# State-space, mixture-of-experts and windowed-attention layers over sixteen resident sequences

A Trainium2 kernel in raw Bass, and a series of changes to it. Each change is traced through the code, then its result is given.

Sixteen sequences stay in SBUF as `X` while four phases run: a state-space layer, a top-2 mixture of eight experts, a second state-space layer and a six-layer windowed-attention transformer. Each phase opens its own `Block`, in which every engine runs its own instruction queue, and counting semaphores wrapped in `Steps` order the queues. The transformer treats its 96 layer-sequence pairs as items of a pipeline: in pass m, `passes()` gives A = m, R = m - 1, B = m - 2, Dn = m - 3 and C = m - 4, and F = m - 5 for the last layer. A is projected and rotated, R is normalised and transposed, B and Dn go through attention, C through the feed-forward block, and F through a final layernorm. The sync queue reloads weights at layer boundaries, makes shifted copies and stores the output.

## The inputs

The reference program's inputs, by name, type and shape:

~~~text
L0_attn_x: float32 [16, 256, 128]
L0_attn_W_in: float32 [256, 128]
L0_attn_b_in: float32 [256]
L0_attn_conv_w: float32 [256, 1, 4]
L0_attn_conv_b: float32 [256]
L0_attn_W_x: float32 [64, 256]
L0_attn_b_x: float32 [64]
L0_attn_W_dt: float32 [64, 256]
L0_attn_b_dt: float32 [64]
L0_attn_A_log: float32 [64]
L0_attn_D_mat: float32 [64, 256]
L0_attn_W_out: float32 [128, 256]
L0_attn_b_out: float32 [128]
L0_ffn_router_gate: float32 [8, 128]
L0_ffn_w_gate: float32 [8, 512, 128]
L0_ffn_router_up: float32 [8, 128]
L0_ffn_w_up: float32 [8, 512, 128]
L0_ffn_router_down: float32 [8, 512]
L0_ffn_w_down: float32 [8, 128, 512]
L1_attn_ln_gamma: float32 [128]
L1_attn_ln_beta: float32 [128]
L1_attn_W_in: float32 [512, 128]
L1_attn_conv_w: float32 [256, 1, 4]
L1_attn_conv_b: float32 [256]
L1_attn_W_out: float32 [128, 256]
L1_attn_A: float32 [16, 16]
L1_attn_Bm: float32 [16, 256]
L1_attn_Cm: float32 [16, 256]
L1_ffn_Wqkv: float32 [6, 128, 3072]
L1_ffn_q_scale: float32 [6, 64]
L1_ffn_k_scale: float32 [6, 64]
L1_ffn_Wo: float32 [6, 1024, 128]
L1_ffn_ln_g: float32 [6, 128]
L1_ffn_ln_b: float32 [6, 128]
L1_ffn_W1: float32 [6, 128, 682]
L1_ffn_b1: float32 [6, 682]
L1_ffn_W2: float32 [6, 341, 128]
L1_ffn_b2: float32 [6, 128]
~~~

## The kernel

This version passes the check below. Parts that the changes do not touch are left out, as marked.

~~~python
from contextlib import ExitStack
import numpy as np
import concourse.bass as bass
from concourse import mybir
F32 = mybir.dt.float32
BF16 = mybir.dt.bfloat16
I32 = mybir.dt.int32
U32 = mybir.dt.uint32
ALU = mybir.AluOpType
ACT = mybir.ActivationFunctionType
AX = mybir.AxisListType
NSEQ, L, D, P = 16, 256, 128, 128
T = L // P
DI = 256
CI = DI // P
TAPS = 4
S0, S1 = 64, 16
NE, FI = 8, 512
CF = FI // P
DEPTH, HEADS, HD, WIN = 6, 16, 64, 32
NW = L // WIN
NG = 4
KEYS = 2 * WIN
HALF = D // 2
HC = 3
EPS = 1e-5
ROUNDS = 3
VRS = 3 + 3 * ROUNDS
MAGIC = float(0x5F3759DF)
class Steps:
    def __init__(self, ctx, nc, name, steps):
        self.sem = ctx.enter_context(nc.semaphore(name))
# ... lines 33 to 40 left out
    def at(self, step, n, back=0):
        return n * self.per + (self.index[step] - back)
def later(n):
    return not isinstance(n, int) or n > 0
def each_sequence(eng, body):
    body(0)
    with eng.Fori(1, NSEQ) as s:
        body(s)
def at_rest(eng):
    eng.nop(nofuse=True)
def power_rsqrt(eng, st, y, var, half):
    eng.tensor_tensor(y, var, half, ALU.pow).then_inc(st.sem, 1)
def vector_rsqrt(v, st, n, step, y, var, h, t):
    def own(k):
        v.wait_ge(st.sem, st.at(step, n, VRS - k))
    own(0)
    v.tensor_scalar(y.bitcast(I32), var.bitcast(I32), 1, None, ALU.logical_shift_right).then_inc(st.sem, 1)
    v.tensor_scalar(h, var, -0.5, None, ALU.mult).then_inc(st.sem, 1)
    own(1)
    v.tensor_scalar(y.bitcast(I32), y.bitcast(I32), -1.0, MAGIC, ALU.mult, ALU.add).then_inc(st.sem, 1)
    for r in range(ROUNDS):
        own(3 + 3 * r)
# ... lines 63 to 67 left out
def layernorm_stats(v, st, n, src, stats, mv, step_in):
    for t in range(T):
        v.bn_stats(stats[:, t, :], src(t)).then_inc(st.sem, 1)
    v.wait_ge(st.sem, st.at(step_in + "bn", n))
    at_rest(v)
    for t in range(T):
        v.bn_aggr(mv[:, t, :], stats[:, t, :]).then_inc(st.sem, 1)
def program(nc, I, out):
    top = ExitStack()
    with top:
        X = top.enter_context(nc.sbuf_tensor("X", [P, NSEQ, T, D], F32))
        ident = top.enter_context(nc.sbuf_tensor("ident", [P, P], F32))
        ssm_phase(nc, I, X, ident)
        moe_phase(nc, I, X, ident)
        ssm2_phase(nc, I, X, ident)
        transformer_phase(nc, I, X, ident, out)
def tools(nc):
    ctx = ExitStack()
    def sb(name, shape, dt=F32):
        return ctx.enter_context(nc.sbuf_tensor(name, shape, dt))
    def ps(name, shape, dt=F32):
        return ctx.enter_context(nc.psum_tensor(name, shape, dt))
    return ctx, sb, ps
def ssm_phase(nc, I, X, ident):
    ctx, sb, ps = tools(nc)
    NP = NSEQ // 2
    GS = NSEQ // 2
    with ctx:
# ... lines 96 to 127 left out
        loaded = ctx.enter_context(nc.semaphore("a_loaded"))
        xl = [ctx.enter_context(nc.semaphore(f"a_xl{i}")) for i in range(4)]
        pset = ctx.enter_context(nc.semaphore("a_pset"))
        vset = ctx.enter_context(nc.semaphore("a_vset"))
        aset = ctx.enter_context(nc.semaphore("a_aset"))
        gset = ctx.enter_context(nc.semaphore("a_gset"))
        biased = ctx.enter_context(nc.semaphore("a_biased"))
# ... lines 135 to 142 left out
        LOADS = 12
        PREP = CI * (TAPS + 2)
        block = ctx.enter_context(nc.Block())
        @block.sync
        def _(e):
            e.dma_start(X[:, 0:4, :, :], I["x"][:, 0:4, :, :]).then_inc(xl[0], 16)
            for dst, src in [(ident[:, :], I["ident"]), (win[:, :, :], I["a_win"]), (wxd[:, :, :], I["a_wxd"]),
                             (cw[:, :, :], I["a_cw"]), (bias_in[:, :, :], I["a_bias_in"]),
                             (svec[0:S0, :], I["a_svec"]), (svec[S0:P, :], I["a_svec"]),
                             (dmt[:, :, :], I["a_dmt"]), (wot[:, :, :], I["a_wot"]),
                             (bout[:, :], I["a_bout"].to_broadcast([P, D])), (ind[:, :], I["ind"])]:
                e.dma_start(dst, src).then_inc(loaded, 16)
            for s in range(4, NSEQ, 4):
                e.dma_start(X[:, s:s + 4, :, :], I["x"][:, s:s + 4, :, :]).then_inc(xl[s // 4], 16)
        @block.gpsimd
        def _(e):
            for i in range(2):
                e.memset(xpad[i][:, :, 0:TAPS - 1], 0.0).then_inc(gset, 1)
            e.wait_ge(loaded, 16 * (LOADS - 1))
            for s in range(NSEQ):
                e.wait_ge(xl[s // 4], 16)
                e.tensor_tensor(res[:, s, :, :], X[:, s, :, :], bout[:, :].unsqueeze(1).to_broadcast([P, T, D]), ALU.add)\
                    .then_inc(biased, 1)
# ... lines 166 to 239 left out
        def _(e):
            e.preload_act_table_set("natural_log_exp_and_others")
            e.wait_ge(loaded, 16 * (LOADS - 1))
            e.activation(ealog[:, 0:1], svec[:, 2:3], ACT.Exp).then_inc(aset, 1)
            e.wait_ge(gset, 2)
            e.wait_ge(vset, PREP + 7)
            def padded(p):
                e.wait_ge(pt.sem, pt.at("xt", p))
                if p >= 2:
                    e.wait_ge(pu_.sem, pu_.at("u", p - 2))
                e.activation(xpad[p % 2][:, :, TAPS - 1:], px[p % 2][:, :, :], ACT.Copy).then_inc(xa.sem, 1)
            padded(0)
            for p in range(NP):
                i = p % 2
                if p + 1 < NP:
                    padded(p + 1)
                e.wait_ge(va.sem, va.at("pre", p))
                e.activation(pre[i][:, 1, :], pre[i][:, 0, :], ACT.Abs).then_inc(aa.sem, 1)
                e.wait_ge(aa.sem, aa.at("abs", p))
                e.activation(pre[i][:, 2, :], pre[i][:, 1, :], ACT.Exp, scale=-1.0).then_inc(aa.sem, 1)
                e.wait_ge(aa.sem, aa.at("exp", p))
                e.activation(pre[i][:, 3, :], pre[i][:, 2, :], ACT.Ln, bias=1.0).then_inc(aa.sem, 1)
                e.wait_ge(va.sem, va.at("dt", p))
                if p >= 2:
                    e.wait_ge(va.sem, va.at("scan", p - 2))
                e.activation(dA[i][:, :], pre[i][:, 0, :], ACT.Exp, scale=ealog[:, 1:2]).then_inc(aa.sem, 1)
# ... lines 266 to 320 left out
def moe_phase(nc, I, X, ident):
    ctx, sb, ps = tools(nc)
    with ctx:
        wg = sb("b_wg", [P, NE, FI])
        wu = sb("b_wu", [P, NE, FI])
        wd = sb("b_wd", [P, CF, NE * D])
        rgu = sb("b_rgu", [P, 2 * NE])
        rd = sb("b_rd", [P, CF, NE])
        iota = sb("b_iota", [P, NE])
        xT = sb("b_xT", [P, L])
        lg = sb("b_lg", [P, 3 * T, NE])
        mx = sb("b_mx", [P, 3 * T, 8])
        ix = sb("b_ix", [P, 3 * T, 8], U32)
        ixf = sb("b_ixf", [P, 3 * T, 8])
        df = sb("b_df", [P, 3 * T])
        ex = sb("b_ex", [P, 3 * T])
# ... lines 337 to 356 left out
        pdown = [pg, pd]
        loaded = ctx.enter_context(nc.semaphore("b_loaded"))
        route = "mx*{0} ix*{0} xf df sm p0 p1 oh*{0} o2*{0} cb"
        pr_ = Steps(ctx, nc, "b_pe_r", f"xt lg ct*{2 * NE}")
        vr = Steps(ctx, nc, "b_dve_r", "lc " + route.format(2 * T) + f" xc*{T * 2 * NE}")
        ar = Steps(ctx, nc, "b_act_r", f"xT ex ctc*{2 * NE}")
        pm_ = Steps(ctx, nc, "b_pe_m", "g*2 u ld d0 d1")
        vm = Steps(ctx, nc, "b_dve_m", "gu lc " + route.format(T) + f" acc0*{NE} acc1*{NE} bn*2 ag*2 ve nw*{VRS} out*2")
        am_ = Steps(ctx, nc, "b_act_m", "sig*2 ex")
        LOADS = 6
        block = ctx.enter_context(nc.Block())
        def passes(run, eng):
            for n in range(NSEQ + 1):
                run((n, n % 2) if n < NSEQ else None, (n - 1, (n - 1) % 2) if n else None)
        @block.sync
        def _(e):
            for dst, src in [(rgu[:, :], I["b_rgu"]), (iota[:, :], I["iota"]), (rd[:, :, :], I["b_rd"]),
                             (wg[:, :, :], I["b_wg"]), (wu[:, :, :], I["b_wu"]), (wd[:, :, :], I["b_wd"])]:
                e.dma_start(dst, src).then_inc(loaded, 16)
        @block.vector
        def _(e):
            e.wait_ge(loaded, 16 * LOADS)
            def top2(st, act, n, a, b):
                e.wait_ge(st.sem, st.at("lc", n))
                at_rest(e)
                for j in range(a, b):
# ... lines 383 to 403 left out
                e.wait_ge(st.sem, st.at("o2", n))
                e.tensor_tensor(cb[:, a:b, :], oh[:, a:b, :], o2[:, a:b, :], ALU.add).then_inc(st.sem, 1)
                e.wait_ge(st.sem, st.at("cb", n))
            def run(R, M):
                if R:
                    n, p = R
                    e.wait_ge(pr_.sem, pr_.at("lg", n))
                    e.tensor_copy(lg[:, 0:2 * T, :], pm[1][:, 0:2 * T * NE].rearrange("p (j n) -> p j n", n=NE))\
                        .then_inc(vr.sem, 1)
                    top2(vr, ar, n, 0, 2 * T)
                    for x in range(2 * NE):
                        for t in range(T):
                            j = 2 * t + x // NE
                            e.tensor_scalar(xc[:, t, x, :], X[:, n, t, :], cb[:, j, x % NE:x % NE + 1],
                                            None, ALU.mult).then_inc(vr.sem, 1)
                if M:
                    m, p = M
                    e.wait_ge(am_.sem, am_.at("sig", m))
                    e.wait_ge(pm_.sem, pm_.at("u", m))
                    e.tensor_tensor(it[:, :, :].rearrange("p c l -> p (c l)"), pu[:, :], sig[:, :], ALU.mult).then_inc(vm.sem, 1)
                    e.wait_ge(pm_.sem, pm_.at("ld", m))
                    e.tensor_copy(lg[:, 2 * T:3 * T, :], pm[1][:, 0:T * NE].rearrange("p (j n) -> p j n", n=NE))\
                        .then_inc(vm.sem, 1)
                    top2(vm, am_, m, 2 * T, 3 * T)
                    for t in range(T):
                        e.wait_ge(pm_.sem, pm_.at(f"d{t}", m))
                        for x in range(NE):
                            if x:
                                e.wait_ge(vm.sem, vm.at(f"acc{t}", m, NE - x))
                            e.scalar_tensor_tensor(acc[:, t, :], pdown[t][:, x * D:(x + 1) * D], cb[:, 2 * T + t, x:x + 1],
                                                   acc[:, t, :] if x else X[:, m, t, :],
                                                   ALU.mult, ALU.add).then_inc(vm.sem, 1)
                    e.wait_ge(vm.sem, vm.at("acc1", m))
                    layernorm_stats(e, vm, m, lambda t: acc[:, t, :], stats, mv, "")
                    e.wait_ge(vm.sem, vm.at("ag", m))
                    e.tensor_scalar(ve[:, :], mv[:, :, 1], EPS, None, ALU.add).then_inc(vm.sem, 1)
                    vector_rsqrt(e, vm, m, "nw", y[:, :], ve[:, :], h[:, :], tt[:, :])
                    e.wait_ge(vm.sem, vm.at("nw", m))
                    for t in range(T):
                        e.tensor_scalar(X[:, m, t, :], acc[:, t, :], mv[:, t, 0:1], y[:, t:t + 1], ALU.subtract, ALU.mult)\
                            .then_inc(vm.sem, 1)
            passes(run, e)
        @block.scalar
        def _(e):
            def run(R, M):
                if R:
                    n, p = R
                    e.wait_ge(pr_.sem, pr_.at("xt", n))
                    e.activation(xT[:, :], pm[0][:, 0:L], ACT.Copy).then_inc(ar.sem, 1)
                    e.wait_ge(vr.sem, vr.at("df", n))
                    e.activation(ex[:, 0:2 * T], df[:, 0:2 * T], ACT.Exp).then_inc(ar.sem, 1)
                if M:
                    m, q = M
                    for j in range(2):
                        e.wait_ge(pm_.sem, pm_.at("g", m, 1 - j))
                        if j == 0 and later(m):
                            e.wait_ge(vm.sem, vm.at("gu", m - 1))
                        e.activation(sig[:, j * 512:(j + 1) * 512], pg[:, j * 512:(j + 1) * 512], ACT.Silu).then_inc(am_.sem, 1)
                if R:
                    for x in range(2 * NE):
                        e.wait_ge(pr_.sem, pr_.at("ct", n, 2 * NE - 1 - x))
                        e.activation(xcT[p][:, x, :], pm[x % 2][:, 0:L], ACT.Copy).then_inc(ar.sem, 1)
                if M:
                    e.wait_ge(vm.sem, vm.at("df", m))
                    e.activation(ex[:, 2 * T:3 * T], df[:, 2 * T:3 * T], ACT.Exp).then_inc(am_.sem, 1)
            passes(run, e)
        @block.tensor
        def _(e):
            e.wait_ge(loaded, 16 * LOADS)
            def run(R, M):
                def r_xt():
                    if R:
                        n, p = R
                        if later(n):
                            e.wait_ge(ar.sem, ar.at("ctc", n - 1))
                        for t in range(T):
                            m = e.transpose(pm[0][:, t * P:(t + 1) * P], X[:, n, t, :], ident[:, :])
                        m.then_inc(pr_.sem, 1)
                def r_lg():
                    if R:
                        n, p = R
                        e.wait_ge(ar.sem, ar.at("xT", n))
                        if n >= 2:
                            e.wait_ge(vm.sem, vm.at("lc", n - 2))
                        for t in range(T):
                            m = e.matmul(pm[1][:, t * 2 * NE:(t + 1) * 2 * NE], xT[:, t * P:(t + 1) * P], rgu[:, :],
                                         start=True, stop=True)
                        m.then_inc(pr_.sem, 1)
                def r_ct(a, b):
                    if R:
                        n, p = R
                        for x in range(a, b):
                            e.wait_ge(vr.sem, vr.at("xc", n, T * (2 * NE - 1 - x)))
                            if x >= 2:
                                e.wait_ge(ar.sem, ar.at("ctc", n, 2 * NE + 1 - x))
# ... lines 499 to 501 left out
                def m_experts(r, a, b):
                    if M:
                        m, p = M
                        w, o = ((wg, pg), (wu, pu))[r]
                        if a == 0:
                            if r == 0:
                                e.wait_ge(ar.sem, ar.at("ctc", m))
                                if later(m):
                                    e.wait_ge(vm.sem, vm.at("acc0", m - 1))
                            elif later(m):
                                e.wait_ge(vm.sem, vm.at("gu", m - 1))
                        for j in range(a, b):
                            for x in range(NE):
# ... lines 515 to 555 left out
def ssm2_phase(nc, I, X, ident):
    ctx, sb, ps = tools(nc)
    NK = 8
    NQ = 8
    NB = 4
    with ctx:
# ... lines 562 to 591 left out
        loaded = ctx.enter_context(nc.semaphore("c_loaded"))
        vset = ctx.enter_context(nc.semaphore("c_vset"))
        bset = ctx.enter_context(nc.semaphore("c_bset"))
        power_v = ctx.enter_context(nc.semaphore("c_power_v"))
        power_p = ctx.enter_context(nc.semaphore("c_power_p"))
        gset = ctx.enter_context(nc.semaphore("c_gset"))
# ... lines 598 to 608 left out
        LOADS = 7 + 2 * NQ
        block = ctx.enter_context(nc.Block())
        @block.sync
        def _(e):
            for dst, src in [(winT[:, :], I["c_winT"]), (winu[:, :, :], I["c_winu"]), (bmT[:, :, :], I["c_bmT"]),
                             (cwb[:, :, :], I["c_cw"].to_broadcast([P, TAPS, DI])), (gb[:, :], I["c_gb"]),
                             (cvb[:, :], I["c_cvb"]), (wot[:, :, :], I["c_wot"])]:
                e.dma_start(dst, src).then_inc(loaded, 16)
            e.wait_ge(gset, 3)
            for q in range(NQ):
                e.dma_start(am[q * S1:(q + 1) * S1, 0, :, q * S1:(q + 1) * S1], I["c_am"]).then_inc(loaded, 16)
                e.dma_start(cm[q * S1:(q + 1) * S1, q, :], I["c_cm"]).then_inc(loaded, 16)
        @block.gpsimd
        def _(e):
            e.memset(am[:, 0, :, :], 0.0).then_inc(gset, 1)
            e.memset(cm[:, :, :], 0.0).then_inc(gset, 1)
            e.memset(bw[:, :], 0.0).then_inc(gset, 1)
            e.memset(xn[:, :, 0:TAPS - 1], 0.0).then_inc(gset, 1)
            for s in range(NSEQ):
                e.wait_ge(vk.sem, vk.at("kc", s))
                e.wait_ge(a2.sem, a2.at("sz", s))
                e.tensor_tensor(yT[s % 2][:, :, :], yT[s % 2][:, :, :], sz[s % 2][:, :, :], ALU.mult).then_inc(g2.sem, 1)
# ... lines 631 to 717 left out
        def _(e):
            e.wait_ge(loaded, 16 * LOADS)
            e.wait_ge(gset, 4)
            def shift(s):
                e.wait_ge(p1.sem, p1.at("xt", s))
                e.activation(xn[:, s, TAPS - 1:], px[:, 0:L], ACT.Identity, bias=gb[:, 1:2], scale=gb[:, 0:1]).then_inc(a1.sem, 1)
            def silu(s):
                e.wait_ge(p1.sem, p1.at("conv", s))
                for c in range(CI):
                    e.activation(sg[:, s, c, :], pc[s % 2][:, c, :], ACT.Silu, bias=cvb[:, c:c + 1]).then_inc(a1.sem, 1)
            for s in range(NSEQ):
                shift(s)
                silu(s)
            for s in range(NSEQ):
                e.wait_ge(p2.sem, p2.at("z", s))
                if s >= 2:
                    e.wait_ge(g2.sem, g2.at("ky", s - 2))
                e.activation(sz[s % 2][:, :, :], pz[:, :, :], ACT.Sigmoid).then_inc(a2.sem, 1)
# ... lines 736 to 782 left out
            def project(s):
                e.wait_ge(g2.sem, g2.at("ky", s))
                if s:
                    e.wait_ge(v2.sem, v2.at("res", s - 1))
                for t in range(T):
                    for c in range(CI):
                        m = e.matmul(po[:, t * P:(t + 1) * P], yT[s % 2][:, c, t * P:(t + 1) * P], wot[:, c, :], start=c == 0, stop=c == CI - 1)
                m.then_inc(p2.sem, 1)
# ... lines 791 to 807 left out
def transformer_phase(nc, I, X, ident, out):
    ctx, sb, ps = tools(nc)
    ORDER = [1, 3, 5, 7, 0, 2, 4, 6]
    N = HEADS * HD
    NP = DEPTH * NSEQ
    RING = 5
    with ctx:
        XT = sb("XT", [P, NSEQ, L])
# ... lines 816 to 838 left out
        V = [sb(f"V{i}", [P, T, 2, N]) for i in range(2)]
# ... lines 840 to 842 left out
        E = [sb(f"E{i}", [P, NW * KEYS]) for i in range(2)]
        PT = [sb(f"PT{i}", [P, NW * KEYS]) for i in range(2)]
# ... lines 845 to 864 left out
        def semaphore(name):
            return ctx.enter_context(nc.semaphore(name))
        const_l, mask_l = semaphore("const_l"), semaphore("mask_l")
        wqkv_l = [semaphore(f"w{k}_l") for k in "qkv"]
        wo_l, w1_l, w2_l = semaphore("wo_l"), semaphore("w1_l"), semaphore("w2_l")
        xs_l = [semaphore(f"xs_l{i}") for i in range(3)]
        ys_l = [semaphore(f"ys_l{i}") for i in range(2)]
        vs_l = [semaphore(f"vs_l{i}") for i in range(2)]
        v_set, g_set, v_tab, stored = semaphore("v_set"), semaphore("g_set"), semaphore("v_tab"), semaphore("stored")
        p_b2 = semaphore("pe_b2")
        p_in, a_in = Steps(ctx, nc, "pe_in", "xt"), Steps(ctx, nc, "act_in", "xt")
        p_q = Steps(ctx, nc, "pe_q", "q")
        a_sq = Steps(ctx, nc, "act_sq", "sq")
        v_rot = Steps(ctx, nc, "dve_rot", "cos sin")
        v_red = Steps(ctx, nc, "dve_red", "rd")
        v_nt = Steps(ctx, nc, "dve_nt", f"mn rs*{VRS}")
        g_add, g_rn = Steps(ctx, nc, "pool_add", "add"), Steps(ctx, nc, "pool_rn", "rn")
        p_tr, a_tr = Steps(ctx, nc, "pe_tr", "a b"), Steps(ctx, nc, "act_tr", "a b")
        p_v, a_v = Steps(ctx, nc, "pe_v", "a b"), Steps(ctx, nc, "act_v", "a b")
        p_s, v_s = Steps(ctx, nc, "pe_s", "s"), Steps(ctx, nc, "dve_s", "mx su")
        a_ex, v_r = Steps(ctx, nc, "act_ex", "ex"), Steps(ctx, nc, "dve_r", "sm rc")
        g_no, p_pt = Steps(ctx, nc, "pool_no", "no"), Steps(ctx, nc, "pe_pt", "pt")
# ... lines 887 to 895 left out
        GSET = 1 + 3 + 2 + 2 * 2
        block = ctx.enter_context(nc.Block())
        def passes():
            for m in range(NP + 5):
                yield [n if 0 <= n < NP else None for n in range(m, m - 5, -1)] + [m - 5 if m - 5 >= NP - NSEQ else None]
        def starts(n):
            return n % NSEQ == 0
        @block.sync
        def _(e):
            e.dma_start(E[0][:, :], I["mask"]).then_inc(mask_l, 16)
            e.dma_start(wqkv[0][:, :], I["wqkv"][0, :, 0:N]).then_inc(wqkv_l[0], 16)
            e.dma_start(tab[:, :, :], I["tab"].rearrange("p t k d -> p t (k d)")).then_inc(const_l, 16)
            e.dma_start(rows[:, :, :], I["rows"].rearrange("l o k d -> o l (k d)").to_broadcast([P, DEPTH, 4 * HD])).then_inc(const_l, 16)
# ... lines 909 to 919 left out
            def fetch_xs(n):
# ... lines 921 to 924 left out
                if n >= 3:
                    e.wait_ge(p_v.sem, p_v.at("b", 2 * (n - 3) + 1))
                shifted(xs[n % 3], n % NSEQ, xs_l[n % 3])
            def fetch_ys(n):
                e.wait_ge(v_wo.sem, v_wo.at("xa", n))
                if n >= 2:
                    e.wait_ge(p_c.sem, p_c.at("back", n - 2))
                shifted(ys[n % 2], n % NSEQ, ys_l[n % 2])
            fetch_xs(0)
            for A, R, B, Dn, C, F in passes():
                if A is not None and A + 1 < NP:
                    fetch_xs(A + 1)
                if A and starts(A):
                    e.wait_ge(p_q.sem, p_q.at("q", 4 * A - 1))
                    e.dma_start(wqkv[1][:, :], I["wqkv"][A // NSEQ, :, N:2 * N]).then_inc(wqkv_l[1], 16)
                if C and starts(C):
                    e.wait_ge(p_c.sem, p_c.at("w2", C - 1))
                    e.dma_start(w1[:, :, :], I["w1"][C // NSEQ, :, :, :]).then_inc(w1_l, 16)
                    e.dma_start(w2[:, :, :], I["w2"][C // NSEQ, :, :, :]).then_inc(w2_l, 16)
                if R is not None:
                    v, w = V[R % 2][:, :, 0, :], V[R % 2][:, :, 1, :]
                    e.wait_ge(a_v.sem, a_v.at("b", 2 * R))
                    e.dma_start(w[WIN:P, 0, :], v[0:P - WIN, 0, :]).then_inc(vs_l[R % 2], 16)
                    e.dma_start(w[0:WIN, 1, :], v[P - WIN:P, 0, :]).then_inc(vs_l[R % 2], 16)
                if Dn is not None:
                    fetch_ys(Dn)
                    if starts(Dn + 1) and Dn + 1 < NP:
                        e.dma_start(wo[:, :, :], I["wo"][(Dn + 1) // NSEQ, :, :, :]).then_inc(wo_l, 16)
                if A is not None and starts(A + 1) and A + 1 < NP:
                    e.wait_ge(p_q.sem, p_q.at("q", 4 * A + 1))
                    e.dma_start(wqkv[0][:, :], I["wqkv"][(A + 1) // NSEQ, :, 0:N]).then_inc(wqkv_l[0], 16)
                if F is not None:
                    f = F - (NP - NSEQ)
                    e.wait_ge(v_f.sem, v_f.at("out", f))
                    e.dma_start(out[:, f, :, :], X[:, f, :, :]).then_inc(stored, 16)
                if R is not None:
                    v, w = V[R % 2][:, :, 0, :], V[R % 2][:, :, 1, :]
                    e.wait_ge(a_v.sem, a_v.at("b", 2 * R + 1))
                    e.dma_start(w[WIN:P, 1, :], v[0:P - WIN, 1, :]).then_inc(vs_l[R % 2], 16)
                    if starts(R + 1) and R + 1 < NP:
                        e.dma_start(wqkv[2][:, :], I["wqkv"][(R + 1) // NSEQ, :, 2 * N:3 * N]).then_inc(wqkv_l[2], 16)
            e.wait_ge(stored, 16 * NSEQ)
        @block.gpsimd
        def _(e):
            e.memset(yh[:, :], -0.5).then_inc(g_set, 1)
            for x in xs + ys:
                e.memset(x[:, 0:1], 0.0).then_inc(g_set, 1)
            for i in range(2):
                e.memset(kT[i][:, :, 0:WIN], 0.0).then_inc(g_set, 1)
                e.memset(V[i][0:WIN, 0, 1, :], 0.0).then_inc(g_set, 1)
            e.wait_ge(g_set, GSET)
            def unit_scale(n, u):
                if n is None:
                    return
                j = 4 * n + u
                if u == 0:
                    e.wait_ge(v_nt.sem, v_nt.at("rs", n))
                e.wait_ge(g_add.sem, g_add.at("add", j))
                r = rot[j % RING][:, :].rearrange("p (h d) -> p h d", d=HD)
                e.tensor_tensor(r, r, rn[n % 2][:, u * HEADS:(u + 1) * HEADS].unsqueeze(2).to_broadcast([P, HEADS, HD]), ALU.mult)\
                    .then_inc(g_rn.sem, 1)
            def rotary_add(n, u):
                if n is None:
                    return
                j = 4 * n + u
                e.wait_ge(v_rot.sem, v_rot.at("sin", j))
                e.tensor_tensor(rot[j % RING][:, :], rot[j % RING][:, :], m2[:, :, :].rearrange("p h d -> p (h d)"), ALU.add)\
                    .then_inc(g_add.sem, 1)
            def by_sum(n, g):
                if n is None:
                    return
                i = 4 * n + g
                e.wait_ge(v_r.sem, v_r.at("rc", i))
                ev = E[i % 2][:, :].rearrange("p (w k) -> p w k", k=KEYS)
                e.tensor_tensor(ev, ev, rc[:, g, :].unsqueeze(2).to_broadcast([P, NW, KEYS]), ALU.mult).then_inc(g_no.sem, 1)
            def root(n):
                if n is None:
                    return
                e.wait_ge(v_c.sem, v_c.at("ve", n))
                power_rsqrt(e, g_c, yr[:, :], ve[:, :], yh[:, :])
            def last_root(n):
                if n is None:
                    return
                e.wait_ge(v_f.sem, v_f.at("ve", n - (NP - NSEQ)))
                power_rsqrt(e, g_f, fyr[:, :], fve[:, :], yh[:, :])
            for A, R, B, Dn, C, F in passes():
                for k in range(4):
                    unit_scale(R, k)
                    by_sum(B, k)
                    rotary_add(A, k)
                    if k == 0:
                        root(C)
                    if k == 1:
                        last_root(F)
        @block.vector
        def _(e):
            e.tensor_copy(identb[:, :], ident[:, :]).then_inc(v_set, 1)
            e.wait_ge(mask_l, 16)
            e.tensor_copy(maskb[:, :], E[0][:, :]).then_inc(v_set, 1)
            e.wait_ge(p_b2, 1)
# ... lines 1025 to 1033 left out
            def less_max(n, g):
                if n is None:
                    return
                i = 4 * n + g
                sv = pS[:, :].rearrange("p (w k) -> p w k", k=KEYS)
                e.wait_ge(p_s.sem, p_s.at("s", i))
                e.tensor_reduce(mx[:, g, :], sv, AX.X, ALU.max).then_inc(v_s.sem, 1)
                e.wait_ge(v_s.sem, v_s.at("mx", i))
                e.tensor_tensor(E[i % 2][:, :].rearrange("p (w k) -> p w k", k=KEYS), sv,
                                mx[:, g, :].unsqueeze(2).to_broadcast([P, NW, KEYS]), ALU.subtract).then_inc(v_s.sem, 1)
            def sums(n, g):
                if n is None:
                    return
                i = 4 * n + g
                e.wait_ge(a_ex.sem, a_ex.at("ex", i))
                e.tensor_reduce(sm[:, g, :], E[i % 2][:, :].rearrange("p (w k) -> p w k", k=KEYS), AX.X, ALU.add).then_inc(v_r.sem, 1)
                e.wait_ge(v_r.sem, v_r.at("sm", i))
                e.reciprocal(rc[:, g, :], sm[:, g, :]).then_inc(v_r.sem, 1)
            def rotate(n, u):
                if n is None:
                    return
                j, w, t = 4 * n + u, u // 2, u % 2
                tl = tabl[n // NSEQ % 2]
                e.wait_ge(a_sq.sem, a_sq.at("sq", j))
                if j >= RING:
                    e.wait_ge(p_tr.sem, p_tr.at("b", j - RING))
                e.tensor_tensor(rot[j % RING][:, :].rearrange("p (h d) -> p h d", d=HD), pQ[:, :].rearrange("p (h d) -> p h d", d=HD),
                                tl[:, t, 2 * w, :].unsqueeze(1).to_broadcast([P, HEADS, HD]), ALU.mult).then_inc(v_rot.sem, 1)
                if j:
                    e.wait_ge(g_add.sem, g_add.at("add", j - 1))
                e.tensor_tensor(m2[:, :, :].rearrange("p h (b d) -> p h b d", b=2),
                                pQ[:, :].rearrange("p (h b d) -> p h b d", b=2, d=HD // 2)[:, :, ::-1, :],
                                tl[:, t, 2 * w + 1, :].rearrange("p (b d) -> p b d", b=2).unsqueeze(1).to_broadcast([P, HEADS, 2, HD // 2]),
                                ALU.mult).then_inc(v_rot.sem, 1)
            def squares(n, u):
                if n is None:
                    return
                j = 4 * n + u
                if u == 0 and n:
                    e.wait_ge(v_nt.sem, v_nt.at("rs", n - 1))
                e.tensor_reduce(n2[:, u * HEADS:(u + 1) * HEADS], sq[:, :].rearrange("p (h d) -> p h d", d=HD), AX.X, ALU.add)\
                    .then_inc(v_red.sem, 1)
            def roots(n):
                if n is None:
                    return
                e.wait_ge(v_red.sem, v_red.at("rd", 4 * n + 3))
                e.tensor_scalar(n2[:, :], n2[:, :], 1e-24, None, ALU.max).then_inc(v_nt.sem, 1)
                vector_rsqrt(e, v_nt, n, "rs", rn[n % 2][:, :], n2[:, :], rh[:, :], rt[:, :])
            def attention_add(n):
                if n is None:
                    return
                s = n % NSEQ
                e.wait_ge(p_wo.sem, p_wo.at("wo", n))
                e.tensor_tensor(XT[:, s, :], pO[:, 0:L], XT[:, s, :], ALU.add).then_inc(v_wo.sem, 1)
            def statistics(n):
                if n is None:
                    return
                e.wait_ge(p_c.sem, p_c.at("back", n))
                layernorm_stats(e, v_c, n, lambda t: pC[:, L + t * P:L + (t + 1) * P], stats, mv, "")
                e.wait_ge(v_c.sem, v_c.at("ag", n))
                e.tensor_scalar(ve[:, :], mv[:, :, 1], EPS, None, ALU.add).then_inc(v_c.sem, 1)
            def normal(n):
                if n is None:
                    return
                e.wait_ge(g_c.sem, g_c.at("rs", n))
                for t in range(T):
                    e.tensor_scalar(xh[:, t, :], pC[:, L + t * P:L + (t + 1) * P], mv[:, t, 0:1], yr[:, t:t + 1],
                                    ALU.subtract, ALU.mult).then_inc(v_c.sem, 1)
            def hidden(n, j):
                if n is None:
                    return
# ... lines 1105 to 1111 left out
            def ffn_add(n):
# ... lines 1113 to 1116 left out
                e.scalar_tensor_tensor(XT[:, s, :], pC[:, 0:L], b2[:, l:l + 1], XT[:, s, :], ALU.add, ALU.add).then_inc(v_c.sem, 1)
            def last_stats(n):
                if n is None:
                    return
                f = n - (NP - NSEQ)
                e.wait_ge(p_f.sem, p_f.at("tr", f))
                xv = X[:, f, :, :].rearrange("p t d -> p (t d)")
                e.tensor_tensor(xv, xv, pM[0][:, 0:L], ALU.add).then_inc(v_f.sem, 1)
                e.wait_ge(v_f.sem, v_f.at("add", f))
                layernorm_stats(e, v_f, f, lambda t: X[:, f, t, :], fst, fmv, "")
                e.wait_ge(v_f.sem, v_f.at("ag", f))
                e.tensor_scalar(fve[:, :], fmv[:, :, 1], EPS, None, ALU.add).then_inc(v_f.sem, 1)
            def last_normal(n):
                if n is None:
                    return
                f = n - (NP - NSEQ)
                e.wait_ge(g_f.sem, g_f.at("rs", f))
                for t in range(T):
                    e.tensor_scalar(X[:, f, t, :], X[:, f, t, :], fmv[:, t, 0:1], fyr[:, t:t + 1], ALU.subtract, ALU.mult)\
                        .then_inc(v_f.sem, 1)
            e.wait_ge(const_l, 64)
            for A, R, B, Dn, C, F in passes():
                if A is not None and starts(A):
                    tables(A)
                less_max(B, 0)
                sums(B, 0)
                rotate(A, 0)
                statistics(C)
                squares(A, 0)
                normal(C)
                less_max(B, 1)
                sums(B, 1)
                rotate(A, 1)
                attention_add(Dn)
                squares(A, 1)
                last_stats(F)
                less_max(B, 2)
                sums(B, 2)
                rotate(A, 2)
                squares(A, 2)
                last_normal(F)
                less_max(B, 3)
                hidden(C, 0)
                sums(B, 3)
                rotate(A, 3)
                hidden(C, 1)
                hidden(C, 2)
                squares(A, 3)
                roots(A)
                ffn_add(C)
        @block.scalar
        def _(e):
            for s in range(NSEQ):
                e.wait_ge(p_in.sem, p_in.at("xt", s))
                e.activation(XT[:, s, :], pM[s % 2][:, 0:L], ACT.Copy).then_inc(a_in.sem, 1)
            e.wait_ge(const_l, 64)
            e.wait_ge(g_set, GSET)
            def exponent(n, g):
                if n is None:
                    return
                i = 4 * n + g
                e.wait_ge(v_s.sem, v_s.at("su", i))
                e.activation(E[i % 2][:, :], E[i % 2][:, :], ACT.Exp, scale=8.0).then_inc(a_ex.sem, 1)
            def square(n, u):
                if n is None:
                    return
                j = 4 * n + u
                e.wait_ge(p_q.sem, p_q.at("q", j))
                if j:
                    e.wait_ge(v_red.sem, v_red.at("rd", j - 1))
                e.activation(sq[:, :], pQ[:, :], ACT.Square).then_inc(a_sq.sem, 1)
            def probs(n, g):
                if n is None:
                    return
# ... lines 1191 to 1201 left out
            def turned(n, u):
# ... lines 1203 to 1206 left out
                for i, half in enumerate("ab"):
                    e.wait_ge(p_tr.sem, p_tr.at(half, j))
                    e.activation(buf[:, 4 * i:4 * i + 4, off + t * P:off + (t + 1) * P], pM[i][:, :].rearrange("p (c t) -> p c t", c=4),
                                 ACT.Copy).then_inc(a_tr.sem, 1)
            def values(n, t):
                if n is None:
                    return
                for i, half in enumerate("ab"):
                    e.wait_ge(p_v.sem, p_v.at(half, 2 * n + t))
                    e.activation(V[n % 2][:, t, 0, i * 512:(i + 1) * 512], pM[i][:, :], ACT.Copy).then_inc(a_v.sem, 1)
            def affine(n):
                if n is None:
                    return
                l = n // NSEQ
                e.wait_ge(p_c.sem, p_c.at("xn", n))
                e.activation(xnT[:, :], pC[:, 0:L], ACT.Identity, bias=vec[:, l, 1:2], scale=vec[:, l, 0:1]).then_inc(a_c.sem, 1)
            def gelu(n, j):
                if n is None:
                    return
                e.wait_ge(p_c.sem, p_c.at("h2" if j == 2 else "h1", n))
                a = L if j == 1 else 0
                e.activation(hh[:, j, :], pC[:, a:a + L], ACT.Gelu, bias=vec[:, n // NSEQ, 2 + HC + j:3 + HC + j]).then_inc(a_c.sem, 1)
            for A, R, B, Dn, C, F in passes():
                probs(Dn, 3)
                exponent(B, 0)
                square(A, 0)
                heads_out(Dn, 3)
                turned(R, 0)
                values(R, 0)
                exponent(B, 1)
                square(A, 1)
                affine(C)
                probs(B, 0)
                turned(R, 1)
                heads_out(B, 0)
                probs(B, 1)
                exponent(B, 2)
                square(A, 2)
                gelu(C, 0)
                gelu(C, 1)
                heads_out(B, 1)
                turned(R, 2)
                gelu(C, 2)
                values(R, 1)
                probs(B, 2)
                exponent(B, 3)
                square(A, 3)
                heads_out(B, 2)
                turned(R, 3)
        @block.tensor
        def _(e):
            bank = [None, None]
            e.wait_ge(const_l, 64)
            e.transpose(pC[:, 0:DEPTH], b2r[:, :], ident[0:DEPTH, 0:DEPTH]).then_inc(p_b2, 1)
            for s in range(NSEQ):
                if s >= 2:
# ... lines 1263 to 1269 left out
            def free(i):
                st, step, n = bank[i]
                e.wait_ge(st.sem, st.at(step, n))
            def scores(n, g):
                if n is None:
                    return
# ... lines 1276 to 1355 left out
            def values(n, t):
                if n is None:
                    return
                if t == 0 and starts(n):
                    e.wait_ge(wqkv_l[2], 16 * (n // NSEQ + 1))
                for i, half in enumerate("ab"):
                    free(i)
                    e.matmul(pM[i][:, :], xs[n % 3][:, t * P:(t + 1) * P], wqkv[2][:, i * 512:(i + 1) * 512], start=True, stop=True)\
                        .then_inc(p_v.sem, 1)
                    bank[i] = (a_v, half, 2 * n + t)
# ... lines 1366 to 1381 left out
            def hidden(n, k):
# ... lines 1383 to 1394 left out
                x.then_inc(p_c.sem, 1)
            def contract(n):
                if n is None:
                    return
# ... lines 1399 to 1403 left out
                x.then_inc(p_c.sem, 1)
            def last(n):
                if n is None:
                    return
# ... lines 1408 to 1410 left out
                for t in range(T):
                    x = e.transpose(pM[0][:, t * P:(t + 1) * P], XT[:, f, t * P:(t + 1) * P], ident[:, :])
                x.then_inc(p_f.sem, 1)
                bank[0] = (v_f, "add", f)
            for A, R, B, Dn, C, F in passes():
                scores(B, 0)
                probs(Dn, 3)
                project(A, 0)
                back(C)
                attend(Dn, 3)
                turn(R, 0)
                values(R, 0)
                scores(B, 1)
                project(A, 1)
                normed(C)
                combine(Dn)
                probs(B, 0)
                turn(R, 1)
                hidden(C, 0)
                attend(B, 0)
                last(F)
                scores(B, 2)
                probs(B, 1)
                project(A, 2)
                attend(B, 1)
                turn(R, 2)
                hidden(C, 1)
                values(R, 1)
                scores(B, 3)
                probs(B, 2)
                project(A, 3)
                hidden(C, 2)
                attend(B, 2)
                turn(R, 3)
                contract(C)
def layout(i):
    f = np.float32
    def rows(a, inner=P):
        return a.reshape(a.shape[0] // inner, inner, *a.shape[1:]).swapaxes(0, 1)
    a = {}
    g = lambda k: np.asarray(i[k])
# ... lines 1452 to 1493 left out
    a["iota"] = np.tile(np.arange(NE, dtype=f), (P, 1))
# ... lines 1495 to 1510 left out
    a["mask"] = np.tile(mask.reshape(WIN, NW * KEYS), (4, 1)).astype(f)
    return {k: np.ascontiguousarray(v) for k, v in a.items()}
def kernel(**inputs):
# ... lines 1514 to 1517 left out
    I = {k: nc.dram_tensor("in_" + k, v.shape, mybir.dt.from_np(v.dtype), kind="ExternalInput").ap() for k, v in arrays.items()}
    out = nc.dram_tensor("out", (P, NSEQ, T, D), F32, kind="ExternalOutput").ap()
# ... lines 1520 to 1523 left out
~~~

## The check

Each version is built for the chip and then run in the instruction-level simulator with its race detector on. The run must end, and the outputs must be finite and agree with the reference within bounds. A version can fail by a data race (a PSUM bank conflict among them), a semaphore race, a deadlock, NaN or inf, wrong values, a read of memory that it has not written, or a refusal by the build. The simulator fills memory that was never written with NaN and refuses most reads of bytes that still belong to an earlier tile.

## Change 1, to the kernel above

~~~diff
--- before.py
+++ after.py
@@ -483,7 +483,7 @@
                     if R:
                         n, p = R
                         e.wait_ge(ar.sem, ar.at("xT", n))
-                        if n >= 2:
+                        if not isinstance(n, int) or n >= 2:
                             e.wait_ge(vm.sem, vm.at("lc", n - 2))
                         for t in range(T):
                             m = e.matmul(pm[1][:, t * 2 * NE:(t + 1) * 2 * NE], xT[:, t * P:(t + 1) * P], rgu[:, :],
@@ -937,15 +937,17 @@
                 if A and starts(A):
                     e.wait_ge(p_q.sem, p_q.at("q", 4 * A - 1))
                     e.dma_start(wqkv[1][:, :], I["wqkv"][A // NSEQ, :, N:2 * N]).then_inc(wqkv_l[1], 16)
+                if R and starts(R):
+                    e.wait_ge(p_v.sem, p_v.at("b", 2 * R - 1))
+                    e.dma_start(wqkv[2][:, :], I["wqkv"][R // NSEQ, :, 2 * N:3 * N]).then_inc(wqkv_l[2], 16)
                 if C and starts(C):
                     e.wait_ge(p_c.sem, p_c.at("w2", C - 1))
                     e.dma_start(w1[:, :, :], I["w1"][C // NSEQ, :, :, :]).then_inc(w1_l, 16)
                     e.dma_start(w2[:, :, :], I["w2"][C // NSEQ, :, :, :]).then_inc(w2_l, 16)
-                if R is not None:
-                    v, w = V[R % 2][:, :, 0, :], V[R % 2][:, :, 1, :]
-                    e.wait_ge(a_v.sem, a_v.at("b", 2 * R))
-                    e.dma_start(w[WIN:P, 0, :], v[0:P - WIN, 0, :]).then_inc(vs_l[R % 2], 16)
-                    e.dma_start(w[0:WIN, 1, :], v[P - WIN:P, 0, :]).then_inc(vs_l[R % 2], 16)
+                if F is not None:
+                    f = F - (NP - NSEQ)
+                    e.wait_ge(v_f.sem, v_f.at("out", f))
+                    e.dma_start(out[:, f, :, :], X[:, f, :, :]).then_inc(stored, 16)
                 if Dn is not None:
                     fetch_ys(Dn)
                     if starts(Dn + 1) and Dn + 1 < NP:
@@ -953,16 +955,13 @@
                 if A is not None and starts(A + 1) and A + 1 < NP:
                     e.wait_ge(p_q.sem, p_q.at("q", 4 * A + 1))
                     e.dma_start(wqkv[0][:, :], I["wqkv"][(A + 1) // NSEQ, :, 0:N]).then_inc(wqkv_l[0], 16)
-                if F is not None:
-                    f = F - (NP - NSEQ)
-                    e.wait_ge(v_f.sem, v_f.at("out", f))
-                    e.dma_start(out[:, f, :, :], X[:, f, :, :]).then_inc(stored, 16)
                 if R is not None:
                     v, w = V[R % 2][:, :, 0, :], V[R % 2][:, :, 1, :]
+                    e.wait_ge(a_v.sem, a_v.at("b", 2 * R))
+                    e.dma_start(w[WIN:P, 0, :], v[0:P - WIN, 0, :]).then_inc(vs_l[R % 2], 16)
+                    e.dma_start(w[0:WIN, 1, :], v[P - WIN:P, 0, :]).then_inc(vs_l[R % 2], 16)
                     e.wait_ge(a_v.sem, a_v.at("b", 2 * R + 1))
                     e.dma_start(w[WIN:P, 1, :], v[0:P - WIN, 1, :]).then_inc(vs_l[R % 2], 16)
-                    if starts(R + 1) and R + 1 < NP:
-                        e.dma_start(wqkv[2][:, :], I["wqkv"][(R + 1) // NSEQ, :, 2 * N:3 * N]).then_inc(wqkv_l[2], 16)
             e.wait_ge(stored, 16 * NSEQ)
         @block.gpsimd
         def _(e):
~~~

The change reorders the sync queue's DMAs in `transformer_phase`, moving the `wqkv[2]` reload to the start of R's layer, the output store before `fetch_ys` and the first V-shift group to the end beside the second, and rewrites a guard in `r_lg`. Two things are to be checked: whether each `wqkv[2]` reload falls between the old layer's last read and the new layer's first, and whether no wait in the new sync order closes a cycle.

Each `values` call issues two matmuls, so an item adds four `p_v` increments. The reload under `if R and starts(R):` waits for `p_v.at("b", 2 * R - 1)`, the last matmul of `values(R - 1, 1)`. The TensorE page of the Trainium skill states that matmuls complete in program order, so every read of the old weights is over. The reload runs for R = 16, 32, 48, 64 and 80 and adds 16 each time. `values(n, 0)` raises its threshold `16 * (n // NSEQ + 1)` at exactly those items, so each layer's first read follows its own load.

In pass m the waits on `p_q` at `4 * A - 1`, on `p_v` and on `"w2"` of C - 1 name calls of pass m - 1. The waits on `v_f`, `v_wo`, `p_q` at `4 * A + 1` and `a_v` name calls of pass m. What they hold back is `ys`, `wo`, `wqkv[0]`, the V shifts and the output store. The first four serve pass m + 1, when Dn becomes C and R becomes B, and the store feeds no engine.

So no call of pass m waits for them, and no cycle closes. In `r_lg`, `n` is an integer, since `passes` in `moe_phase` runs over `range(NSEQ + 1)`, so the guard selects the same items.

Verdict: it passes the check.

Result: the version passed the check.

## Change 2, to the kernel above

This one passes the check and is taken as given; a later change starts from it.

~~~diff
--- before.py
+++ after.py
@@ -72,6 +72,19 @@
     at_rest(v)
     for t in range(T):
         v.bn_aggr(mv[:, t, :], stats[:, t, :]).then_inc(st.sem, 1)
+def pool_rsqrt(eng, st, n, step, y, h, t):
+    def own(k):
+        eng.wait_ge(st.sem, st.at(step, n, 4 * ROUNDS - k))
+    for r in range(ROUNDS):
+        if r:
+            own(4 * r)
+        eng.tensor_tensor(t, y, y, ALU.mult).then_inc(st.sem, 1)
+        own(1 + 4 * r)
+        eng.tensor_tensor(t, t, h, ALU.mult).then_inc(st.sem, 1)
+        own(2 + 4 * r)
+        eng.tensor_scalar(t, t, 1.0, 1.5, ALU.mult, ALU.add).then_inc(st.sem, 1)
+        own(3 + 4 * r)
+        eng.tensor_tensor(y, y, t, ALU.mult).then_inc(st.sem, 1)
 def program(nc, I, out):
     top = ExitStack()
     with top:
~~~

## Change 3, to the kernel above

~~~diff
--- before.py
+++ after.py
@@ -937,6 +937,9 @@
                 if A and starts(A):
                     e.wait_ge(p_q.sem, p_q.at("q", 4 * A - 1))
                     e.dma_start(wqkv[1][:, :], I["wqkv"][A // NSEQ, :, N:2 * N]).then_inc(wqkv_l[1], 16)
+                if R and starts(R):
+                    e.wait_ge(p_v.sem, p_v.at("b", 2 * R - 1))
+                    e.dma_start(wqkv[2][:, :], I["wqkv"][R // NSEQ, :, 2 * N:3 * N]).then_inc(wqkv_l[2], 16)
                 if C and starts(C):
                     e.wait_ge(p_c.sem, p_c.at("w2", C - 1))
                     e.dma_start(w1[:, :, :], I["w1"][C // NSEQ, :, :, :]).then_inc(w1_l, 16)
~~~

The change adds to the sync queue a `wqkv[2]` load at the start of each layer of R after the first, behind a wait on `p_v`, and keeps the existing load at the end of the pass. Two things are to be checked: whether `wqkv_l[2]` reaching the count in `values` means that no load of `wqkv[2]` is in flight, and whether every such load follows the last matmul reading the old weights.

In the pass with R = 15, the kept line `if starts(R + 1) and R + 1 < NP:` loads layer 1 into `wqkv[2]`. In the next pass R = 16, and the added line loads the same source into the same bytes. `values(16, 0)` waits for 32 on `wqkv_l[2]`: layer 0's 16 and 16 more. Two loads now supply 32 more, so the threshold can be met while one of them is still writing.

Both loads do follow the last reader of layer 0. The first stands behind `a_v.at("b", 31)`, the second behind `p_v.at("b", 31)`. That second wait was already met when the first load was issued, so it says nothing about that load. The DMA page of the Trainium skill states that the same queue or engine does not order two DMAs; only the completion semaphore does. The two writes of `wqkv[2]` are unordered.

Layer 1's bytes are equal in both. The count then runs one load ahead, a second fault: `values(32, 0)` waits for 48, which layer 1's pair already reaches. The unordered writes come first, at R = 16.

Verdict: it fails with a data race.

Result: the version failed with a data race.

~~~text
RaceCondition: Single-core race (core 0)
WRITE(wv) without proper synchronization with prior op WRITE(wv) that updates wv_l to 32, but this WRITE only waited on wv_l >= 16. Both are SDMA packets (numbered per (queue, engine) ring, over the whole run, in the order their producers registered them): prior is packets on HWDGE queue of SP (qSPDynamicHW) engines 0,1,2,3,4,5,6,7,8,9,10,11,12,13,14,15 (#169 on engine 0); current is packets on HWDGE queue of SP (qSPDynamicHW) engines 0,1,2,3,4,5,6,7,8,9,10,11,12,13,14,15 (#172 on engine 0): same ring (engine 0), but no packet from #169 up to (not including) #172 carries DMB or WB, and a bit o [cut]
[cut]
~~~

## Change 4, on top of change 2

~~~diff
--- before.py
+++ after.py
@@ -890,7 +890,8 @@
         a_sq = Steps(ctx, nc, "act_sq", "sq")
         v_rot = Steps(ctx, nc, "dve_rot", "cos sin")
         v_red = Steps(ctx, nc, "dve_red", "rd")
-        v_nt = Steps(ctx, nc, "dve_nt", f"mn rs*{VRS}")
+        v_nt = Steps(ctx, nc, "dve_nt", "mn sh hf sd")
+        g_nt = Steps(ctx, nc, "pool_nt", f"rs*{4 * ROUNDS}")
         g_add, g_rn = Steps(ctx, nc, "pool_add", "add"), Steps(ctx, nc, "pool_rn", "rn")
         p_tr, a_tr = Steps(ctx, nc, "pe_tr", "a b"), Steps(ctx, nc, "act_tr", "a b")
         p_v, a_v = Steps(ctx, nc, "pe_v", "a b"), Steps(ctx, nc, "act_v", "a b")
@@ -991,7 +992,9 @@
                     return
                 j = 4 * n + u
                 if u == 0:
-                    e.wait_ge(v_nt.sem, v_nt.at("rs", n))
+                    e.wait_ge(v_nt.sem, v_nt.at("sd", n))
+                    pool_rsqrt(e, g_nt, n, "rs", rn[n % 2][:, :], rh[:, :], rt[:, :])
+                    e.wait_ge(g_nt.sem, g_nt.at("rs", n))
                 e.wait_ge(g_add.sem, g_add.at("add", j))
                 r = rot[j % RING][:, :].rearrange("p (h d) -> p h d", d=HD)
                 e.tensor_tensor(r, r, rn[n % 2][:, u * HEADS:(u + 1) * HEADS].unsqueeze(2).to_broadcast([P, HEADS, HD]), ALU.mult)\
@@ -1083,7 +1086,7 @@
                     return
                 j = 4 * n + u
                 if u == 0 and n:
-                    e.wait_ge(v_nt.sem, v_nt.at("rs", n - 1))
+                    e.wait_ge(v_nt.sem, v_nt.at("sd", n - 1))
                 e.tensor_reduce(n2[:, u * HEADS:(u + 1) * HEADS], sq[:, :].rearrange("p (h d) -> p h d", d=HD), AX.X, ALU.add)\
                     .then_inc(v_red.sem, 1)
             def roots(n):
@@ -1091,7 +1094,14 @@
                     return
                 e.wait_ge(v_red.sem, v_red.at("rd", 4 * n + 3))
                 e.tensor_scalar(n2[:, :], n2[:, :], 1e-24, None, ALU.max).then_inc(v_nt.sem, 1)
-                vector_rsqrt(e, v_nt, n, "rs", rn[n % 2][:, :], n2[:, :], rh[:, :], rt[:, :])
+                y = rn[n % 2][:, :].bitcast(I32)
+                e.wait_ge(v_nt.sem, v_nt.at("mn", n))
+                e.tensor_scalar(y, n2[:, :].bitcast(I32), 1, None, ALU.logical_shift_right).then_inc(v_nt.sem, 1)
+                if n:
+                    e.wait_ge(g_nt.sem, g_nt.at("rs", n - 1))
+                e.tensor_scalar(rh[:, :], n2[:, :], -0.5, None, ALU.mult).then_inc(v_nt.sem, 1)
+                e.wait_ge(v_nt.sem, v_nt.at("sh", n))
+                e.tensor_scalar(y, y, -1.0, MAGIC, ALU.mult, ALU.add).then_inc(v_nt.sem, 1)
             def attention_add(n):
                 if n is None:
                     return
@@ -1244,8 +1254,8 @@
                 exponent(B, 0)
                 square(A, 0)
                 heads_out(Dn, 3)
+                values(R, 0)
                 turned(R, 0)
-                values(R, 0)
                 exponent(B, 1)
                 square(A, 1)
                 affine(C)
@@ -1431,8 +1441,8 @@
                 project(A, 0)
                 back(C)
                 attend(Dn, 3)
+                values(R, 0)
                 turn(R, 0)
-                values(R, 0)
                 scores(B, 1)
                 project(A, 1)
                 normed(C)
~~~

The change moves the Newton rounds of the query and key norms from the vector queue to GpSimd through `pool_rsqrt` and `g_nt`, and issues `values(R, 0)` before turn 0 on the scalar and tensor queues. Two things are to be checked: whether `v_nt`, `g_nt` and earlier waits order every reuse of `rn`, `rh` and `rt`, and whether both queues still use the `pM` banks in one order.

`v_nt` has four steps per item and `g_nt` has 4 * ROUNDS = 12. GpSimd starts `pool_rsqrt` behind `v_nt.at("sd", n)`, count 4n + 4, which needs all four vector steps complete, so `rn[n % 2]` holds the seed and `rh` is ready. Inside, `own` separates the dependent steps, and `unit_scale` multiplies behind `g_nt.at("rs", n)`. `rh` is rewritten only after `g_nt.at("rs", n - 1)`, which GpSimd reaches first in pass n behind `"sd"` of n - 1, and `rt` is used by GpSimd alone. `rn[n % 2]` was last read by `unit_scale(n - 2, 3)` in pass n - 1. `roots(n)` follows `rotate(n, 3)`, which waits for `rotary_add(n, 2)` of pass n on GpSimd, a strict FIFO queue by the PSUM page of the Trainium skill. `squares(n + 1, 0)` overwrites `n2` behind `"sd"`, after `"mn"`, `"sh"` and `"hf"`, which read it.

On the tensor queue the calls whose `pM` banks the scalar queue drains now run `values(R, 0)`, turns 0, 1 and 2, `values(R, 1)`, turn 3. The scalar queue drains `values(R, 0)`, turned 0, 1 and 2, `values(R, 1)`, turned 3, the same order; `last(F)`, still between turns 1 and 2, is drained by the vector queue as before. `values(R, 0)` follows turn 3 of the pass before, whose drain ends that scalar pass, so `free(i)` can be met.

Verdict: it passes the check.

Result: the version passed the check.
